# A change to a kernel

A Trainium2 kernel in Tile for eight cores. Each change is traced through the code before it is run; then its result is given, and at the end why.

## The inputs

From the reference program:

~~~python
kernel_name = 'mk_hybrid_d1_jaxref_r4_0f8b5d'
~~~

The reference program's inputs, by name, type and shape, before any split over the cores:

~~~text
L0_attn_a_x: bfloat16 [1, 2048, 512]
L0_attn_a_q_kernel: bfloat16 [512, 512]
L0_attn_a_k_kernel: bfloat16 [512, 128]
L0_attn_a_v_kernel: bfloat16 [512, 128]
L0_attn_a_out_kernel: bfloat16 [512, 512]
L0_attn_b_W_in: bfloat16 [512, 2096]
L0_attn_b_conv_w: bfloat16 [1056, 4]
L0_attn_b_conv_b: bfloat16 [1056]
L0_attn_b_A_log: bfloat16 [16]
L0_attn_b_D_skip: bfloat16 [16]
L0_attn_b_dt_bias: bfloat16 [16]
L0_attn_b_norm_w: bfloat16 [1024]
L0_attn_b_W_out: bfloat16 [1024, 512]
L0_ffn_gate_w: bfloat16 [1408, 512]
L0_ffn_up_w: bfloat16 [1408, 512]
L0_ffn_down_w: bfloat16 [512, 1408]
L0_ffn_gate_s: bfloat16 [1408]
L0_ffn_up_s: bfloat16 [1408]
L0_ffn_down_s: bfloat16 [512]
~~~

## The kernel

This version passes the check below. Parts that the changes do not touch are left out, as marked.

~~~python
import numpy as np
import concourse.bass as bass
from concourse import mybir
BF = mybir.dt.bfloat16
F32 = mybir.dt.float32
I32 = mybir.dt.int32
AF = mybir.ActivationFunctionType
ALU = mybir.AluOpType
AX = mybir.AxisListType
ALLCORES = ("core_a", "core_b", "hbm")
GRP = [list(range(8))]
NI = 11
def input_shard_spec():
    return {"L0_attn_a_x": (None, ALLCORES, None)}
def _tables():
    import ml_dtypes
    p = np.arange(128)
    ident = np.eye(128)
    t1 = (p[:, None] > p[None, :]).astype(np.float32)
    t2 = (p[:, None] <= p[None, :]).astype(np.float32)
    bd = ((p[:, None] // 16) == (np.arange(512)[None, :] // 64)).astype(np.float32)
    ones = np.ones((128, 128))
# ... lines 23 to 38 left out
def kernel(tc, ins, outs):
    nc = tc.nc
    V, S, T, G = nc.vector, nc.scalar, nc.tensor, nc.gpsimd
# ... lines 42 to 49 left out
    with ExitStack() as es:
        P = es.enter_context(tc.sbuf_pool(name="pp", bufs=1))
        W = es.enter_context(tc.sbuf_pool(name="ww", bufs=2))
        def pt(shape, dt, name):
            return P.tile(shape, dt, name=name)
        def wt(shape, dt, name, bufs=None):
            return W.tile(shape, dt, name=name, tag=name, **({} if bufs is None else {"bufs": bufs}))
        P0P = tc.sbuf_pool(name="p0s", bufs=1)
        P0 = P0P.__enter__()
        def w0(shape, dt, name):
            return P0.tile(shape, dt, name=name, tag=name, bufs=2)
        def p0t(shape, dt, name):
            return P0.tile(shape, dt, name=name)
# ... lines 63 to 69 left out
        ident = cst[:, 0:128]
        T1 = cst[:, 128:256]
        T2 = cst[:, 256:384]
        ones = cst[:, 384:512]
        bdm = cst[:, 512:1024]
        wqkv = p0t([128, 4, 768], BF, "wqkv")
# ... lines 76 to 101 left out
        nw = pt([128, 8], BF, "nw")
        with nc.allow_non_contiguous_dma(reason="small parameter loads"):
            for a in range(2):
                o = pid * 128 + 384 * a
# ... lines 106 to 112 left out
            nc.sync.dma_start(out=cw[:], in_=ins["L0_attn_b_conv_w"][0:1024, :].rearrange("(k p) w -> p k w", p=128))
            nc.sync.dma_start(out=cwB[:], in_=ins["L0_attn_b_conv_w"][1024:1040, :].unsqueeze(0).to_broadcast([8, 16, 4]))
            nc.sync.dma_start(out=cwC[:], in_=ins["L0_attn_b_conv_w"][1040:1056, :].unsqueeze(0).to_broadcast([8, 16, 4]))
            nc.sync.dma_start(out=cbr[:], in_=ins["L0_attn_b_conv_b"].rearrange("(o c) -> o c", o=1))
            nc.sync.dma_start(out=dtb[:], in_=ins["L0_attn_b_dt_bias"].rearrange("(o c) -> o c", o=1))
            nc.sync.dma_start(
                out=alog[:], in_=ins["L0_attn_b_A_log"].rearrange("(o c) -> o c", o=1).to_broadcast([128, 16])
            )
            for e in range(2):
                nc.sync.dma_start(
                    out=dsk[64 * e : 64 * e + 64, :],
                    in_=ins["L0_attn_b_D_skip"].rearrange("(k e) -> e k", e=2)[e : e + 1, :].to_broadcast([64, 8]),
                )
            nc.sync.dma_start(out=nw[:], in_=ins["L0_attn_b_norm_w"].rearrange("(k p) -> p k", p=128))
        eps = pt([128, 2], F32, "eps")
        V.memset(eps[:, 0:1], 1e-5)
        V.memset(eps[:, 1:2], 1e-6)
        def rsq_act(var, n, scale, eps_col, name):
            l = wt([128, n], F32, name + "_l")
            S.activation(l[:], var, AF.Ln, bias=eps[:, eps_col : eps_col + 1], scale=scale)
            r = wt([128, n], F32, name + "_r")
            S.activation(r[:], l[:], AF.Exp, scale=-0.5)
            return r
        def rsq_newton(var, eps_v, name):
            v = wt([128, 1], F32, name + "_v")
            V.tensor_scalar(v[:], var, eps_v, None, op0=ALU.add)
            yi = wt([128, 1], I32, name + "_i")
            V.tensor_scalar(yi[:], v[:].bitcast(I32), 1, None, op0=ALU.logical_shift_right)
            y = wt([128, 1], F32, name + "_y0")
            V.tensor_scalar(y[:].bitcast(I32), yi[:], -1, 1597463007, op0=ALU.mult, op1=ALU.add)
            hv = wt([128, 1], F32, name + "_hv")
            V.tensor_scalar(hv[:], v[:], -0.5, None, op0=ALU.mult)
            for it in range(3):
                a = wt([128, 1], F32, f"{name}_a{it}")
                V.scalar_tensor_tensor(a[:], y[:], hv[:], y[:], op0=ALU.mult, op1=ALU.mult)
                y2 = wt([128, 1], F32, f"{name}_y{it + 1}")
                V.scalar_tensor_tensor(y2[:], a[:], 1.5, y[:], op0=ALU.add, op1=ALU.mult)
                y = y2
            return y
        def layernorm_gen(src, dst, bank, fast=False, wait=0):
            st = wt([128, 6], F32, "bst")
# ... lines 154 to 162 left out
            for _ in range(wait):
                yield
            tp = bank(BF)
            for k in range(4):
                T.transpose(tp[:, 128 * k : 128 * k + 128], xn[:, 128 * k : 128 * k + 128], ident)
            V.tensor_copy(dst, tp[:, 0:512].rearrange("p (k t) -> p k t", k=4))
        def layernorm_T(src, dst, bank, fast=False):
            for _ in layernorm_gen(src, dst, bank, fast):
                pass
        def rsq(var, scale, eps_col, name):
            return rsq_act(var, 1, scale, eps_col, name)
        KVW = 256 + 2 * 136
        send = p0t([128, KVW], BF, "send")
        vsend = send[:, 256:KVW].rearrange("p (c g d) -> p c g d", c=2, g=4)
        V.memset(send[:, 256:KVW], 1.0)
        kv = pt([128, 8, KVW], BF, "kv")
        qT = pt([128, 2, 2, 4, 128], BF, "qT")
        PSA = tc.psum_pool(name="pa", bufs=1)
        pa = PSA.__enter__()
        def sptile():
            return pa.tile([128, 2, 512], F32, name="sp", tag="sp", bufs=3)
        def mbank(dt=F32):
            if dt == F32:
                return pa.tile([128, 512], F32, name="mb", tag="mb")
            return pa.tile([128, 1024], BF, name="mb16", tag="mb")
        with tc.manual_schedule(engines={mybir.EngineType.PE, mybir.EngineType.Activation}):
# ... lines 189 to 191 left out
            V.memset(wz[:], 0.0)
            wm = mbank()
            for _ in range(10):
                T.matmul(wm[:], lhsT=wz[:, 0:128], rhs=wz[:], start=True, stop=True)
            pk = spa[:, 0, :].rearrange("p (h c) -> p h c", h=2)
            pkt = spa[:, 1, :]
            pq = [spc[:, h, :] for h in range(2)]
            tps = [spb[:, h, :].bitcast(BF) for h in range(2)]
            lns = [layernorm_gen(xt[:, h, :], xnT1[:, h], lambda dt, h=h: tps[h], fast=True, wait=1) for h in range(2)]
            for h in range(2):
                next(lns[h])
# ... lines 203 to 216 left out
            kb = P0.tile([128, 2, 4, 2, 16], BF, name="kb")
            V.tensor_copy(kb[:].rearrange("p h g b c -> p h (g b c)"), pk[:, :, 0:128])
            kr = P0.tile([128, 2, 64], BF, name="kr")
            V.tensor_tensor(kr[:], rope[:], rk[:].unsqueeze(2).to_broadcast([128, 2, 64]), op=ALU.mult)
            ka = P0.tile([128, 2, 4, 32], BF, name="ka")
            kbb = P0.tile([128, 2, 4, 2, 16], BF, name="kbb")
            V.tensor_tensor(ka[:], kb[:].rearrange("p h g b c -> p h g (b c)"), kr[:, :, 0:32].unsqueeze(2).to_broadcast([128, 2, 4, 32]), op=ALU.mult)
            for e in range(2):
                V.tensor_tensor(kbb[:, :, :, e, :], kb[:, :, :, 1 - e, :], kr[:, :, 32 + 16 * e : 48 + 16 * e].unsqueeze(2).to_broadcast([128, 2, 4, 16]), op=ALU.mult)
            kf = P0.tile([128, 2, 128], BF, name="kf")
            V.tensor_tensor(kf[:].rearrange("p h c -> p (h c)"), ka[:].rearrange("p h g d -> p (h g d)"), kbb[:].rearrange("p h g b c -> p (h g b c)"), op=ALU.add)
            for h in range(2):
                S.activation(vsend[:, h, :, 0:32], pk[:, h, 128:256].rearrange("p (g d) -> p g d", g=4), AF.Copy)
            for h in range(2):
                for u in range(2):
                    T.matmul(
                        pkt[64 * h : 64 * h + 64, 128 * u : 128 * u + 128],
                        lhsT=kf[:, h, 64 * u : 64 * u + 64],
                        rhs=ident,
                        start=True,
                        stop=True,
                        tile_position=(0, 64 * h),
                        skip_group_check=True,
                    )
            V.tensor_copy(send[:, 0:256], pkt[:, 0:256])
            with tc.collective(replica_groups=GRP, shared_outs=[kv[:]], sems=1) as cc:
                (rs,) = cc.sems
                inc = cc.remote_dma_broadcast_einops(kv[:], send[:], remote_sem=rs, repeat="R p c -> S p R c")
                cc.wait_inc(rs, inc, acquire=[kv[:]])
            with nc.allow_non_contiguous_dma(reason="weight loads"):
                for w_, src in (
                    (wo, ins["L0_attn_a_out_kernel"].rearrange("(k p) n -> p k n", p=128)),
                    (win, ins["L0_attn_b_W_in"].rearrange("(k p) n -> p k n", p=128)),
                    (wout, ins["L0_attn_b_W_out"].rearrange("(k p) n -> p k n", p=128)),
                ):
                    G.tensor_copy(w_[0:1, 0, 0:1], kv[0:1, 0, 0:1])
                    nc.sync.dma_start(out=w_[:], in_=src)
            def q_start(h):
                sq = w0([128, 512], BF, "sqq")
                S.activation(sq[:], pq[h], AF.Square, accum_out=ssq[:, h : h + 1])
                rq = rsq_act(ssq[:, h : h + 1], 1, 1.0 / 512, 1, "rmsq")
                b = w0([128, 16, 2, 16], BF, "bq")
                S.activation(b[:].rearrange("p a b c -> p (a b c)"), pq[h], AF.Copy)
                return b, rq
            def q_finish(h, b, rq):
                rr = w0([128, 64], BF, "rrq")
                V.tensor_scalar(rr[:], rope[:, h, :], rq[:], None, op0=ALU.mult)
                a = w0([128, 16, 32], BF, "aq")
                bb = w0([128, 16, 2, 16], BF, "bbq")
                V.tensor_tensor(a[:], b[:].rearrange("p a b c -> p a (b c)"), rr[:, 0:32].unsqueeze(1).to_broadcast([128, 16, 32]), op=ALU.mult)
                for e in range(2):
                    V.tensor_tensor(bb[:, :, e, :], b[:, :, 1 - e, :], rr[:, 32 + 16 * e : 48 + 16 * e].unsqueeze(1).to_broadcast([128, 16, 16]), op=ALU.mult)
                f = pt([128, 2, 4, 2, 32], BF, f"fq{h}")
                for u in range(2):
                    V.tensor_tensor(
                        f[:, u].rearrange("p j e d -> p e j d"),
                        a[:].rearrange("p (u e j) d -> p u e j d", u=2, e=2)[:, u],
                        bb[:].rearrange("p (u e j) b c -> p u e j (b c)", u=2, e=2)[:, u],
                        op=ALU.add,
                    )
                yield
                for u in range(2):
                    pt_ = mbank()
                    for j in range(4):
                        for c in range(2):
                            T.matmul(
                                pt_[64 * c : 64 * c + 64, 128 * j : 128 * j + 128],
                                lhsT=f[:, u, j].rearrange("p e d -> p (e d)"),
                                rhs=ident,
                                start=True,
                                stop=True,
                                tile_position=(0, 64 * c),
                                skip_group_check=True,
                            )
                    V.tensor_copy(qT[:, h, u].rearrange("p j t -> p (j t)"), pt_[:])
                    yield
            q0 = q_start(0)
            for k in range(4):
                T.matmul(pq[1], lhsT=xnT1[:, 1, k, :], rhs=wqkv[:, k, 0:512], start=(k == 0), stop=(k == 3))
            for _ in q_finish(0, *q0):
                pass
            q1 = q_finish(1, *q_start(1))
            next(q1)
            S.preload_act_table_set("exp_and_others")
        f32s = pt([128, 64], F32, "f32s")
        def f32copy(off, src, n):
            V.tensor_copy(f32s[:, off : off + n], src)
            return f32s[:, off : off + n]
        P0P.__exit__(None, None, None)
        LATE = es.enter_context(tc.sbuf_pool(name="late", bufs=1, reuse_waits="tile"))
        def lt_(shape, dt, name):
            return LATE.tile(shape, dt, name=name)
        diag = lt_([128, 8, 4, 128], BF, "diag")
        wsend = diag[:].rearrange("p k w t -> p (k w t)")[:, 0:3072].rearrange("p (a n c) -> p a n c", a=2, n=3)
        WA = [pt([128, 8, 3, 512], BF, f"WA{a}") for a in range(2)]
        def weights():
            gsf = f32copy(0, gs[:], 2)
            usf = f32copy(2, us[:], 2)
            dsf = f32copy(4, dsc[:], 4)
            for a in range(2):
                V.tensor_scalar(gw[:, a, :], gw[:, a, :], gsf[:, a : a + 1], None, op0=ALU.mult)
                V.tensor_scalar(uw[:, a, :], uw[:, a, :], usf[:, a : a + 1], None, op0=ALU.mult)
                for k in range(4):
                    V.tensor_scalar(dw[:, a, k, :], dw[:, a, k, :], dsf[:, k : k + 1], None, op0=ALU.mult)
                yield
                tp = mbank(BF)
                for k in range(4):
                    T.transpose(tp[:, 128 * k : 128 * k + 128], gw[:, a, 128 * k : 128 * k + 128], ident)
                    T.transpose(tp[:, 512 + 128 * k : 640 + 128 * k], uw[:, a, 128 * k : 128 * k + 128], ident)
                V.tensor_copy(wsend[:, a, 0:2, :].rearrange("p n c -> p (n c)"), tp[:])
                yield
                tp = mbank(BF)
                for k in range(4):
                    T.transpose(tp[:, 128 * k : 128 * k + 128], dw[:, a, k, :], ident)
                V.tensor_copy(wsend[:, a, 2, :], tp[:, 0:512])
                yield
                with tc.collective(replica_groups=GRP, shared_outs=[WA[a][:]], sems=1) as cc:
                    (rs,) = cc.sems
                    ov = WA[a][:].rearrange("p r n c -> p r (n c)")
                    inc = cc.remote_dma_broadcast_einops(ov, wsend[:, a].rearrange("p n c -> p (n c)"), remote_sem=rs, repeat="R p c -> S p R c")
                    cc.wait_inc(rs, inc, acquire=[WA[a][:]])
        def unit(n):
            return (0, n) if n < 8 else (1, n - 3)
        def gT(k, n):
            a, r = unit(n)
            return WA[a][:, r, 0, 128 * k : 128 * k + 128]
        def uT(k, n):
            a, r = unit(n)
            return WA[a][:, r, 1, 128 * k : 128 * k + 128]
        def dT(n):
            a, r = unit(n)
            return WA[a][:, r, 2, :]
        encT = pt([128, 2, 4, 128], BF, "encT")
        SC = float(1.0 / np.sqrt(np.float32(32.0)))
        pending = []
        cur = [mbank]
        def anybank(dt=F32):
            return cur[0](dt)
        def attention():
            def scores(h, u, r):
                sp = [sptile() for _ in range(2)]
                for c in range(2):
                    for e in range(2):
                        o = 64 * c + 32 * e
                        T.matmul(
                            sp[c][:, e, :],
                            lhsT=kv[o : o + 32, r, 128 * u : 128 * u + 128],
                            rhs=qT[o : o + 32, h, u].rearrange("p j t -> p (j t)"),
                            start=True,
                            stop=True,
                            tile_position=(o, 0),
                        )
                return sp
            steps = [(h, u, r) for h in range(2) for u in range(2) for r in range(8)]
            nxt = scores(*steps[0])
            for i, (h, u, r) in enumerate(steps):
                sp = nxt
                if r == 0:
                    acc = pa.tile([128, 8, 34], F32, name="acc", tag="acc")
                prs = []
                for c in range(2):
                    pr = wt([128, 2, 512], BF, "pr", bufs=4)
                    S.activation(pr[:], sp[c][:], AF.Exp, scale=SC)
                    prs.append(pr)
                if i + 1 < len(steps):
                    nxt = scores(*steps[i + 1])
                def pv(c, prs=prs, acc=acc, u=u, r=r):
                    for e in range(2):
                        for j in range(4):
                            o = 256 + 136 * c + 34 * (2 * u + e)
                            T.matmul(
                                acc[:, 4 * e + j, 0:33],
                                lhsT=prs[c][:, e, 128 * j : 128 * j + 128],
                                rhs=kv[:, r, o : o + 33],
                                start=(r == 0 and c == 0 and e == 0 and j == 0),
                                stop=(r == 7 and c == 1 and e == 1 and j == 3),
                                skip_group_check=True,
                            )
                pv(0)
                yield
                pv(1)
                if r == 7:
                    rcp = wt([128, 8], F32, "rcp")
                    V.reciprocal(rcp[:], acc[:, :, 32])
                    enc = wt([128, 8, 32], BF, "enc")
                    V.tensor_tensor(enc[:], acc[:, :, 0:32], rcp[:].unsqueeze(2).to_broadcast([128, 8, 32]), op=ALU.mult)
                    def finish(enc=enc, u=u, h=h):
                        tp = anybank(BF)
                        ev = enc[:].rearrange("p a b -> p (a b)")
                        for e in range(2):
                            T.transpose(tp[:, 128 * e : 128 * e + 128], ev[:, 128 * e : 128 * e + 128], ident)
                        V.tensor_copy(encT[:, h, 2 * u : 2 * u + 2, :], tp[:, 0:256].rearrange("p (e t) -> p e t", e=2))
                    pending.append(finish)
        A = pt([128, 16], F32, "A")
        winBC = pt([128, 4, 2, 8, 16], BF, "winBC")
        cbz = pt([128, 1280], BF, "cbz")
        dtz = pt([128, 16], BF, "dtz")
        diagB = lt_([128, 4, 128], BF, "diagB")
        diagC = lt_([128, 4, 128], BF, "diagC")
        diagD = lt_([128, 8, 128], BF, "diagD")
        zs = lt_([128, 8, 256], BF, "zs")
        xpre = lt_([128, 10, 259], BF, "xpre")
        cwf = pt([128, 40], F32, "cwf")
        bwz = lt_([128, 2, 2, 8, 128], BF, "bwz")
        def weights_b():
            G.memset(cbz[:], 0.0)
            G.memset(dtz[:], 0.0)
            G.tensor_copy(cbz[0:1, 0:1024], cbr[:, 0:1024])
            G.tensor_copy(dtz[0:1, :], dtb[:])
            for m in range(2):
                o = 2048 + 16 * m
                G.tensor_copy(winBC[:, :, m], win[:, :, o : o + 16].unsqueeze(2).to_broadcast([128, 4, 8, 16]))
                o = 1024 + 16 * m
                G.tensor_copy(
                    cbz[0:1, 1024 + 128 * m : 1152 + 128 * m].rearrange("p (a b) -> p a b", a=8),
                    cbr[:, o : o + 16].unsqueeze(1).to_broadcast([1, 8, 16]),
                )
            for c in range(2):
                G.memset(bwz[:, c], 0.0)
            yield
            G.tensor_copy(cwf[:, 0:32], cw[:].rearrange("p k w -> p (k w)"))
            G.tensor_copy(cwf[:, 32:36], cwB[:])
            G.tensor_copy(cwf[:, 36:40], cwC[:])
            for k in range(8):
                for w in range(4):
                    G.tensor_scalar(diag[:, k, w, :], ident, cwf[:, 4 * k + w : 4 * k + w + 1], None, op0=ALU.mult)
                yield
            for w in range(4):
                G.tensor_scalar(diagB[:, w, :], ident, cwf[:, 32 + w : 33 + w], None, op0=ALU.mult)
                G.tensor_scalar(diagC[:, w, :], ident, cwf[:, 36 + w : 37 + w], None, op0=ALU.mult)
            G.tensor_copy(f32s[:, 26:34], dsk[:])
            G.tensor_copy(f32s[:, 34:42], nw[:])
            dskf, nwf = f32s[:, 26:34], f32s[:, 34:42]
            yield
            for k in range(8):
                G.tensor_scalar(diagD[:, k, :], ident, dskf[:, k : k + 1], None, op0=ALU.mult)
                G.tensor_scalar(wout[:, k, :], wout[:, k, :], nwf[:, k : k + 1], None, op0=ALU.mult)
                yield
            al = wt([128, 16], F32, "al")
            G.tensor_scalar(al[:], alog[:], 87.0, None, op0=ALU.min)
            ae = wt([128, 16], F32, "ae")
            S.activation(ae[:], al[:], AF.Exp)
            G.tensor_scalar(A[:], ae[:], -1.0, None, op0=ALU.mult)
            yield
        x3 = x1
        xn3T = pt([128, 4, 259], BF, "xn3T")
        def ffn(xin, h, xout, bank, tanh=False, fast=False, ship=None):
            xT = wt([128, 4, 128], BF, "fxT")
            yield from layernorm_gen(xin, xT[:], bank, fast=fast, wait=3 if tanh else 0)
            yield
            if not tanh and ship is None:
                S.preload_act_table_set("silu_and_others")
            hid = wt([128, NI, 128], BF, "hid")
            sg = wt([128, NI, 128], BF, "sg", bufs=1)
            step = 3 if tanh else 4
            for n0 in range(0, NI, step):
# ... lines 473 to 480 left out
                if tanh:
                    gb = wt([128, 384], BF, "gb")
                    V.tensor_copy(gb[:, 0:w], pg[:, 0:w])
                    yield
                    th = wt([128, 384], BF, "th")
                    S.activation(th[:, 0:w], gb[:, 0:w], AF.Tanh, scale=0.5)
                    hg_ = wt([128, 384], BF, "hgt")
                    V.tensor_scalar(hg_[:, 0:w], th[:, 0:w], 0.5, 0.5, op0=ALU.mult, op1=ALU.add)
                    V.tensor_tensor(sgv, hg_[:, 0:w], gb[:, 0:w], op=ALU.mult)
                else:
# ... lines 491 to 496 left out
                V.tensor_tensor(hid[:, n0:n1, :].rearrange("p n t -> p (n t)"), sgv, pu[:, 0:w], op=ALU.mult)
                yield
            if not tanh and ship is None:
                S.preload_act_table_set("natural_log_exp_and_others")
            if tanh:
                yield "down"
            if ship is not None:
                for a in (0, 256):
                    po = bank()
                    for n in range(NI):
                        T.matmul(po[:, 0:256], lhsT=hid[:, n, :], rhs=dT(n)[:, a : a + 256], start=(n == 0), stop=(n == NI - 1))
                    V.tensor_tensor(xout[:, a : a + 256], xin[:, a : a + 256], po[:, 0:256], op=ALU.add)
                    ship(a, a + 256)
                return
            po = bank()
            for n in range(NI):
                T.matmul(po[:], lhsT=hid[:, n, :], rhs=dT(n), start=(n == 0), stop=(n == NI - 1))
                if tanh and n % 3 == 2:
                    yield True
            if tanh:
                yield "add"
            V.tensor_tensor(xout, xin, po[:], op=ALU.add)
            yield
        def chain1(h, bank, tanh=False):
            po = bank()
            for j in range(4):
                T.matmul(po[:], lhsT=encT[:, h, j, :], rhs=wo[:, j, :], start=(j == 0), stop=(j == 3))
                if tanh and j == 1:
                    yield True
            V.tensor_tensor(x1[:, h, :], xt[:, h, :], po[:], op=ALU.add)
            yield
            yield from ffn(x1[:, h, :], h, x2[:, h, :], bank, tanh=tanh, fast=not tanh)
            yield from layernorm_gen(x2[:, h, :], xn3T[:, :, 3 + 128 * h : 131 + 128 * h], bank, fast=not tanh, wait=3 if tanh else 0)
            yield
        def run(gen):
            for _ in gen:
                pass
        actorder = es.enter_context(tc.manual_schedule(engines={mybir.EngineType.Activation}))
        with tc.manual_schedule(engines={mybir.EngineType.PE}):
            holding = state = False
            def first_side():
                yield from q1
                yield from weights()
            side = first_side()
            for i, _ in enumerate(attention()):
                if not holding:
                    while pending:
                        pending.pop(0)()
                if i == 13:
                    run(side)
                    run(weights_b())
                if i == 17:
                    side = chain1(0, anybank, tanh=True)
                if i != 16 and not (state == "down" and i > 27):
                    state = next(side, False)
                    if state == "down" and i <= 27:
                        state = next(side, False)
                    holding = state is True
        PSA.__exit__(None, None, None)
        PSB = tc.psum_pool(name="pb", bufs=8)
        pb = PSB.__enter__()
        def bank(dt=F32):
            if dt == F32:
                return pb.tile([128, 512], F32, name="xb", tag="xb")
            return pb.tile([128, 1024], BF, name="xb16", tag="xb")
        cur[0] = bank
        def warm(n):
            wmt = bank()
            for _ in range(n):
                T.matmul(wmt[:], lhsT=ident, rhs=cst[:, 0:512], start=True, stop=True)
        def ln_xn(src, newton=False):
            st = wt([128, 6], F32, "bst")
            V.bn_stats(st[:], src)
            mv = wt([128, 2], F32, "bmv")
            V.bn_aggr(mv[:], st[:])
            r = rsq_newton(mv[:, 1:2], 1e-5, "lnn") if newton else rsq_act(mv[:, 1:2], 1, 1.0, 0, "lnr")
            xn = wt([128, 512], BF, "xn")
            V.tensor_scalar(xn[:], src, mv[:, 0:1], r[:], op0=ALU.subtract, op1=ALU.mult)
            return xn
        def ln_T(xn, dst):
            tp = bank(BF)
            for k in range(4):
                T.transpose(tp[:, 128 * k : 128 * k + 128], xn[:, 128 * k : 128 * k + 128], ident)
            V.tensor_copy(dst, tp[:, 0:512].rearrange("p (k t) -> p k t", k=4))
        def gates(xT, hid, n0):
            n1 = min(NI, n0 + 4)
            w = (n1 - n0) * 128
            pg, pu = bank(), bank()
            for wT, pp in ((gT, pg), (uT, pu)):
                for n in range(n0, n1):
                    o = 128 * (n - n0)
                    for k in range(4):
                        T.matmul(pp[:, o : o + 128], lhsT=wT(k, n), rhs=xT[:, k, :], start=(k == 0), stop=(k == 3))
            sg = wt([128, 512], BF, "sgt")
            S.activation(sg[:, 0:w], pg[:, 0:w], AF.Silu)
            V.tensor_tensor(hid[:, n0:n1, :].rearrange("p n t -> p (n t)"), sg[:, 0:w], pu[:, 0:w], op=ALU.mult)
        with tc.manual_schedule(engines={mybir.EngineType.PE}):
            while pending:
                pending.pop(0)()
            S.preload_act_table_set("natural_log_exp_and_others")
            hs = pt([128, 4, 3], BF, "hs")
            hg = pt([128, 9, 12], BF, "hg")
            V.memset(hg[:, 0, :], 0.0)
            xs = lt_([128, 10, 256], BF, "xs")
            xdt = lt_([128, 2, 1024], BF, "xdt")
            xT_ = lt_([128, 2, 1024], BF, "xT_")
            dtA = pt([128, 2, 16], BF, "dtA")
            dtR = pt([128, 2, 16, 16], BF, "dtR")
            ecum = pt([128, 2, 2, 128], BF, "ecum")
            cp = pt([128, 2, 2, 128], BF, "cp")
            tot = pt([128, 2, 2], F32, "tot")
            etot = pt([128, 2, 2], F32, "etot")
            S0 = pt([128, 2, 2, 64], F32, "S0")
            Mt = kv[:].rearrange("p r c -> p (r c)")[:, 0:4096].rearrange("p (c h t) -> p c h t", c=2, h=16)
            gath = win[:].rearrange("p k n -> p (k n)")[:, 0:8192].rearrange("p (r n c) -> p r n c", r=8, n=2)
            osend = encT[:].rearrange("p h k t -> p h (k t)")
            Hb = qT[:].rearrange("p h u j t -> p h u (j t)")
            def inx(h, q, eng):
                c0 = 3 + 128 * h
                px = bank()
                nm = 4 if q < 2 else 2
                for m in range(nm):
                    for k in range(4):
                        if q < 2:
                            o = 1024 + 128 * (4 * q + m)
                            lt = win[:, k, o : o + 128]
                        else:
                            lt = winBC[:, k, m].rearrange("p a b -> p (a b)")
                        T.matmul(px[:, 128 * m : 128 * m + 128], lhsT=lt, rhs=xn3T[:, k, c0 : c0 + 128], start=(k == 0), stop=(k == 3))
                dst = xpre[:, 4 * q : 4 * q + nm, c0 : c0 + 128]
                src = px[:, 0 : 128 * nm].rearrange("p (m t) -> p m t", m=nm)
                if eng is V:
                    V.tensor_copy(dst, src)
                else:
                    return lambda: S.activation(dst, src, AF.Copy)
            def inz(h, q):
                c0 = 3 + 128 * h
                pz = bank()
                for m in range(4):
                    n = 4 * q + m
                    for k in range(4):
                        T.matmul(pz[:, 128 * m : 128 * m + 128], lhsT=win[:, k, 128 * n : 128 * n + 128], rhs=xn3T[:, k, c0 : c0 + 128], start=(k == 0), stop=(k == 3))
                return lambda: S.activation(zs[:, 4 * q : 4 * q + 4, 128 * h : 128 * h + 128], pz[:].rearrange("p (m t) -> p m t", m=4), AF.Silu)
            def conv(h, q):
                t0 = 128 * h
                pc = bank()
                nm = 4 if q < 2 else 2
                for i in range(nm):
                    m = 4 * q + i
                    o = 128 * i
                    for w in range(4):
                        dg = diag[:, m, w, :] if m < 8 else (diagB if m == 8 else diagC)[:, w, :]
                        T.matmul(pc[:, o : o + 128], lhsT=dg, rhs=xpre[:, m, t0 + w : t0 + w + 128], start=(w == 0), stop=False)
                    T.matmul(pc[:, o : o + 128], lhsT=cbz[:, 128 * m : 128 * m + 128], rhs=ones, start=False, stop=True)
                return lambda: S.activation(xs[:, 4 * q : 4 * q + nm, t0 : t0 + 128], pc[:, 0 : 128 * nm].rearrange("p (m t) -> p m t", m=nm), AF.Silu)
            po = bank()
            for j in range(4):
                T.matmul(po[:], lhsT=encT[:, 1, j, :], rhs=wo[:, j, :], start=(j == 0), stop=(j == 3))
            V.tensor_tensor(x1[:, 1, :], xt[:, 1, :], po[:], op=ALU.add)
            xn2 = ln_xn(x1[:, 1, :])
            S.preload_act_table_set("silu_and_others")
            while True:
                state = next(side, None)
                if state == "add":
                    break
            fx = wt([128, 4, 128], BF, "fxT")
# ... lines 663 to 665 left out
            gates(fx, hid, 0)
            xn3a = ln_xn(x2[:, 0, :], newton=True)
            gates(fx, hid, 4)
            ln_T(xn3a, xn3T[:, :, 3:131])
# ... lines 670 to 672 left out
            for n in range(NI):
                T.matmul(po[:], lhsT=hid[:, n, :], rhs=dT(n), start=(n == 0), stop=(n == NI - 1))
            V.tensor_tensor(x2[:, 1, :], x1[:, 1, :], po[:], op=ALU.add)
            xn3b = ln_xn(x2[:, 1, :])
            evs = [inx(0, q, S) for q in (2, 0, 1)]
# ... lines 678 to 680 left out
            V.tensor_copy(hs[:], xn3T[:, :, 256:259])
            with tc.collective(replica_groups=GRP, shared_outs=[hg[:, 1:9, :]], sems=1) as cc:
                (rs,) = cc.sems
                inc = cc.remote_dma_broadcast_einops(hg[:, 1:9, :], hs[:].rearrange("p k t -> p (k t)"), remote_sem=rs, repeat="R p c -> S p R c")
                cc.wait_inc(rs, inc, acquire=[hg[:, 1:9, :]])
            pd = bank()
            for c in range(2):
                for k in range(4):
                    T.matmul(pd[:, 16 * c : 16 * c + 16], lhsT=xn3T[:, k, 3 + 128 * c : 131 + 128 * c], rhs=win[:, k, 2080:2096], start=(k == 0), stop=False)
                T.matmul(pd[:, 16 * c : 16 * c + 16], lhsT=ones, rhs=dtz[:], start=False, stop=True)
            ab = wt([128, 32], F32, "ab")
            mx = wt([128, 32], F32, "mx")
            V.tensor_scalar(mx[:], pd[:, 0:32], 0.0, None, op0=ALU.max)
            V.scalar_tensor_tensor(ab[:], pd[:, 0:32], 0.0, mx[:], op0=ALU.min, op1=ALU.subtract)
            e1 = wt([128, 32], F32, "e1")
            S.activation(e1[:], ab[:], AF.Exp)
            l1 = wt([128, 32], F32, "l1")
            S.activation(l1[:], e1[:], AF.Ln, bias=1.0)
            dt = pt([128, 2, 16], F32, "dt")
            V.tensor_tensor(dt[:].rearrange("p c h -> p (c h)"), mx[:], l1[:], op=ALU.add)
            da = wt([128, 2, 16], F32, "da")
            V.tensor_tensor(da[:], dt[:], A[:].unsqueeze(1).to_broadcast([128, 2, 16]), op=ALU.mult)
            V.tensor_scalar(dtA[:], da[:], -104.0, None, op0=ALU.max)
            V.tensor_copy(dtR[:], dtA[:].unsqueeze(3).to_broadcast([128, 2, 16, 16]))
            t1a = WA[1][:, 0:3].rearrange("p r n c -> p (r n c)")[:, 0:4096].rearrange("p (i m t) -> p i m t", i=8, m=4)
            def decay_in(c, q, eng):
                eng.tensor_tensor(t1a[:, 4 * c + q], T1.unsqueeze(1).to_broadcast([128, 4, 128]), dtA[:, c, 4 * q : 4 * q + 4].unsqueeze(2).to_broadcast([128, 4, 128]), op=ALU.mult)
            def decay(c, q):
                pl = bank()
                for m in range(4):
                    T.matmul(pl[:, 128 * m : 128 * m + 128], lhsT=t1a[:, 4 * c + q, m, :], rhs=T2, start=True, stop=True)
                S.activation(Mt[:, c, 4 * q : 4 * q + 4, :].rearrange("p m t -> p (m t)"), pl[:], AF.Exp)
            dq = [(1, q) for q in range(4)] + [(0, q) for q in range(4)]
            for i_ in (0, 2, 4, 6):
# ... lines 715 to 719 left out
            pf = bank()
            T.matmul(pf[:, 0:32], lhsT=T1, rhs=dtA[:].rearrange("p c h -> p (c h)"), start=True, stop=True)
            ef = wt([128, 32], F32, "ef")
            S.activation(ef[:], pf[:, 0:32], AF.Exp)
            wv = pt([128, 2, 16], F32, "wv")
            V.tensor_tensor(wv[:].rearrange("p c h -> p (c h)"), ef[:], dt[:].rearrange("p c h -> p (c h)"), op=ALU.mult)
            pcu = bank()
            for c in range(2):
                for g in range(2):
                    o = 256 * c + 128 * g
                    T.matmul(pcu[:, o : o + 128], lhsT=dtR[:, c, 8 * g : 8 * g + 8, :].rearrange("p a b -> p (a b)"), rhs=T2, start=True, stop=True)
            S.activation(ecum[:].rearrange("p c g t -> p (c g t)"), pcu[:], AF.Exp)
            V.tensor_copy(tot[:], pcu[:].rearrange("p (c g t) -> p c g t", c=2, g=2)[:, :, :, 127])
            S.activation(etot[:], tot[:], AF.Exp)
            decay(*dq[0])
            decay(*dq[1])
# ... lines 736 to 738 left out
            decay(*dq[4])
            convs.append(conv(1, 1))
            for i_ in (5, 6, 7):
                decay(*dq[i_])
# ... lines 743 to 757 left out
            def state_T(c):
                tsl = slice(128 * c, 128 * c + 128)
                tb = bank(BF)
                T.transpose(tb[:, 0:128], xs[:, 8, tsl], ident)
                bt = wt([128, 16], BF, "bt")
                V.tensor_copy(bt[:], tb[:, 0:16])
                for g in range(2):
                    dst = bwz[:, c, g].rearrange("p h m -> p (h m)")
                    dst = bass.AP(dst.tensor, dst.offset, [list(dst.ap[0]), [144, 8], [1, 16]])
                    V.tensor_tensor(dst, bt[:].unsqueeze(1).to_broadcast([128, 8, 16]), wv[:, c, 8 * g : 8 * g + 8].unsqueeze(2).to_broadcast([128, 8, 16]), op=ALU.mult)
                tp = bank(BF)
                for k in range(8):
                    T.transpose(tp[:, 128 * k : 128 * k + 128], xs[:, k, tsl], ident)
                V.tensor_copy(xT_[:, c, :], tp[:])
            def state_mm(c):
                pst = bank()
                for g in range(2):
                    for hh in range(8):
                        T.matmul(pst[:, 64 * g : 64 * g + 64], lhsT=bwz[:, c, g, hh, :], rhs=xT_[:, c, 512 * g + 64 * hh : 512 * g + 64 * hh + 64], start=(hh == 0), stop=(hh == 7))
                V.tensor_copy(S0[:, c], pst[:, 0:128].rearrange("p (g q) -> p g q", g=2))
                hq = "p (h q) -> p h q"
                G.tensor_tensor(xdt[:, c, :].rearrange(hq, h=16), xT_[:, c, :].rearrange(hq, h=16), dt[:, c].unsqueeze(2).to_broadcast([128, 16, 64]), op=ALU.mult)
            def mask(c):
                tsl = slice(128 * c, 128 * c + 128)
                pg = bank()
                T.matmul(pg[:, 0:128], lhsT=xs[0:16, 8, tsl], rhs=xs[0:16, 9, tsl], start=True, stop=True)
                gm = wt([128, 128], BF, "gm")
                V.tensor_tensor(gm[:], pg[:, 0:128], T2, op=ALU.mult)
                V.tensor_tensor(cp[:, c], ecum[:, c], xs[:, 9, tsl].unsqueeze(1).to_broadcast([128, 2, 128]), op=ALU.mult)
                return gm
# ... lines 788 to 822 left out
            H = pt([128, 2, 2, 64], BF, "H")
# ... lines 824 to 854 left out
            def inter(c, b, py):
                for m in range(4):
                    T.matmul(py[:, 128 * m : 128 * m + 128], lhsT=Hb[:, c, b, 128 * m : 128 * m + 128], rhs=cp[:, c, b, :], start=False, stop=(m == 3), skip_group_check=True)
# ... lines 858 to 917 left out
~~~

## The check

Each version is built for the chip and then run in the instruction-level simulator with its race detector on. The run must end, and the outputs must be finite and agree with the reference within bounds. A version can fail by a data race, a semaphore race, a deadlock, NaN or inf, wrong values, a read of memory that it has not written, or a refusal by the build. The simulator fills memory that was never written with NaN and refuses most reads of bytes that still belong to an earlier tile. Tile gives a tile its slot at its first write; tiles of one tag take their slots in the order in which the code first writes them, while other ready work may be reordered; a deadlock over slots is found when the kernel is built.

## Change 1, to the kernel above

~~~diff
--- before.py
+++ after.py
@@ -251,6 +251,7 @@
                 ):
                     G.tensor_copy(w_[0:1, 0, 0:1], kv[0:1, 0, 0:1])
                     nc.sync.dma_start(out=w_[:], in_=src)
+            fqs = []
             def q_start(h):
                 sq = w0([128, 512], BF, "sqq")
                 S.activation(sq[:], pq[h], AF.Square, accum_out=ssq[:, h : h + 1])
@@ -267,6 +268,7 @@
                 for e in range(2):
                     V.tensor_tensor(bb[:, :, e, :], b[:, :, 1 - e, :], rr[:, 32 + 16 * e : 48 + 16 * e].unsqueeze(1).to_broadcast([128, 16, 16]), op=ALU.mult)
                 f = pt([128, 2, 4, 2, 32], BF, f"fq{h}")
+                fqs.append(f)
                 for u in range(2):
                     V.tensor_tensor(
                         f[:, u].rearrange("p j e d -> p e j d"),
@@ -352,6 +354,67 @@
         cur = [mbank]
         def anybank(dt=F32):
             return cur[0](dt)
+        LIM = 400.0
+        xs = lt_([128, 10, 256], BF, "xs")
+        enc_true = xs[:].rearrange("p m t -> p (m t)")[:, 0:1024].rearrange("p (h n d) -> p h n d", h=2, n=16)
+        flag = pt([128, 1], I32, "flag")
+        def guard_check():
+            G.memset(enc_true, 0.0)
+            nsq = wt([128, 2, 16], F32, "nsq", bufs=1)
+            for h in range(2):
+                sqf = WA[1][:, h, 0, :]
+                fv = fqs[h][:].rearrange("p u j e d -> p (u j e d)")
+                V.tensor_tensor(sqf, fv, fv, op=ALU.mult)
+                V.tensor_reduce(nsq[:, h], sqf.rearrange("p (n d) -> p n d", d=32), axis=AX.X, op=ALU.add)
+                yield
+            nm = wt([128, 1], F32, "nsqm", bufs=1)
+            V.tensor_reduce(nm[:], nsq[:].rearrange("p h n -> p (h n)"), axis=AX.X, op=ALU.max)
+            ind = wt([128, 1], BF, "nind", bufs=1)
+            V.tensor_scalar(ind[:], nm[:], LIM, None, op0=ALU.is_gt)
+            yield
+            pc = mbank()
+            T.matmul(pc[:, 0:1], lhsT=ones, rhs=ind[:], start=True, stop=True)
+            V.tensor_scalar(flag[:], pc[:, 0:1], 0.5, None, op0=ALU.is_gt)
+            yield
+        def true_max_rows():
+            pf_ = WA[1][:, 0:2].rearrange("p r n c -> p (r n c)")
+            prob = pf_[:, 0:2048]
+            probT = WA[1][:, 2:4].rearrange("p r n c -> p (r n c)")[:, 0:2048].rearrange("p (s t) -> p s t", s=16)
+            for h in range(2):
+                for hd in range(16):
+                    u, e, j = hd // 8, (hd // 4) % 2, hd % 4
+                    def logits(k):
+                        o, r0 = 64 * (k // 2) + 32 * e, 4 * (k % 2)
+                        ps = mbank()
+                        T.matmul(
+                            ps[:].rearrange("p (r s) -> p r s", r=4),
+                            lhsT=qT[o : o + 32, h, u, j, :],
+                            rhs=kv[o : o + 32, r0 : r0 + 4, 128 * u : 128 * u + 128],
+                            start=True,
+                            stop=True,
+                            tile_position=(o, 0),
+                        )
+                        return ps
+                    m4 = wt([128, 4], F32, "tm4", bufs=1)
+                    for k in range(4):
+                        V.tensor_reduce(m4[:, k : k + 1], logits(k)[:], axis=AX.X, op=ALU.max)
+                    nm = wt([128, 1], F32, "tnm", bufs=1)
+                    V.tensor_reduce(nm[:], m4[:], axis=AX.X, op=ALU.max)
+                    V.tensor_scalar(nm[:], nm[:], -SC, None, op0=ALU.mult)
+                    for k in range(4):
+                        S.activation(prob[:, 512 * k : 512 * k + 512], logits(k)[:], AF.Exp, scale=SC, bias=nm[:])
+                    for k in range(2):
+                        tp = mbank(BF)
+                        for i in range(8):
+                            T.transpose(tp[:, 128 * i : 128 * i + 128], prob[:, 1024 * k + 128 * i : 1024 * k + 128 * i + 128], ident)
+                        V.tensor_copy(probT[:, 8 * k : 8 * k + 8, :].rearrange("p s t -> p (s t)"), tp[:])
+                    pv = mbank()
+                    for k in range(16):
+                        o = 256 + 136 * (k // 8) + 34 * (2 * u + e)
+                        T.matmul(pv[:, 0:33], lhsT=probT[:, k, :], rhs=kv[:, k % 8, o : o + 33], start=(k == 0), stop=(k == 15))
+                    rc = wt([128, 1], F32, "trc", bufs=1)
+                    V.reciprocal(rc[:], pv[:, 32:33])
+                    V.tensor_scalar(enc_true[:, h, hd, :], pv[:, 0:32], rc[:], None, op0=ALU.mult)
         def attention():
             def scores(h, u, r):
                 sp = [sptile() for _ in range(2)]
@@ -400,6 +463,11 @@
                     V.reciprocal(rcp[:], acc[:, :, 32])
                     enc = wt([128, 8, 32], BF, "enc")
                     V.tensor_tensor(enc[:], acc[:, :, 0:32], rcp[:].unsqueeze(2).to_broadcast([128, 8, 32]), op=ALU.mult)
+                    V.copy_predicated(
+                        enc[:].rearrange("p a b -> p (a b)"),
+                        flag[:].to_broadcast([128, 256]),
+                        enc_true[:, h, 8 * u : 8 * u + 8, :].rearrange("p a b -> p (a b)"),
+                    )
                     def finish(enc=enc, u=u, h=h):
                         tp = anybank(BF)
                         ev = enc[:].rearrange("p a b -> p (a b)")
@@ -536,13 +604,18 @@
             holding = state = False
             def first_side():
                 yield from q1
+                yield from guard_check()
                 yield from weights()
             side = first_side()
             for i, _ in enumerate(attention()):
                 if not holding:
                     while pending:
                         pending.pop(0)()
-                if i == 13:
+                if i == 5:
+                    flagged = nc.values_load(flag[0:1, 0:1], min_val=0, max_val=1)
+                    with tc.If(flagged > 0):
+                        true_max_rows()
+                if i == 14:
                     run(side)
                     run(weights_b())
                 if i == 17:
@@ -597,7 +670,6 @@
             hs = pt([128, 4, 3], BF, "hs")
             hg = pt([128, 9, 12], BF, "hg")
             V.memset(hg[:, 0, :], 0.0)
-            xs = lt_([128, 10, 256], BF, "xs")
             xdt = lt_([128, 2, 1024], BF, "xdt")
             xT_ = lt_([128, 2, 1024], BF, "xT_")
             dtA = pt([128, 2, 16], BF, "dtA")
~~~

### Trace

1. The diff, hunk by hunk.
   - `fqs = []` and `fqs.append(f)`: keep handles to the two `fq{h}` tiles in pool `pp`, [128, 2, 4, 2, 32] BF.
   - New block: moves `xs` earlier in the LATE pool, with `enc_true` as a view of its first 1024 columns. It adds `flag` ([128, 1] I32, pool `pp`), `guard_check` (a generator using `WA[1]`, `nsq`, `nsqm`, `nind` and tag `mb`) and `true_max_rows` (`WA[1]`, tag `mb`, tags `tm4`, `tnm`, `trc`).
   - `attention`: adds `V.copy_predicated` on `enc`, with mask `flag` and data `enc_true`.
   - `first_side`: puts `guard_check` between `q1` and `weights`. The driver gets an `i == 5` branch with `nc.values_load(flag[0:1, 0:1], ...)` and `tc.If`; `i == 13` becomes `i == 14`.
   - The later `xs = lt_(...)` is removed.

2. `fqs`. `q_finish(0, ...)` runs to its end and `next(q1)` runs `q_finish(1, ...)` to its first `yield`, which stands after the adds into `f`. Both tiles are therefore appended and written before `attention()` starts, in order h = 0, 1. Each row is 2·4·2·32 = 512 elements, matching `WA[1][:, h, 0, :]`. Pool `pp` stays open after `P0P.__exit__`, so the tiles outlive P0. This hunk closes.

3. `xs` and `enc_true`. `xs` has 10·256 = 2560 columns; 1024 = 2·16·32 fits the view. `G.memset(enc_true, 0.0)` writes every byte that `copy_predicated` later reads. GpSimd touches SBUF only here. Writes of `xs` after the attention loop come from `conv`; they follow the last `enc_true` read at i = 31, and Tile orders such a write after the read. The old allocation is removed, so one tile of that name remains.

4. Steps of the side generator. `q_finish` yields once after `f`, then once for each `u`, three yields in all. `next(q1)` consumed the first. Two remain when `first_side` takes over `q1`. `guard_check` yields inside `for h in range(2)` (two), once after `ind`, and once after the write of `flag`: four yields.

5. Driver order. `attention()` yields once per step, at the `yield` between `pv(0)` and `pv(1)`, so i runs from 0 to 31. In the body, the `i == 5` branch stands above `state = next(side, False)`. The second `next` needs `state == "down"`, which neither `q1` nor `guard_check` yields. So the side advances exactly once per i, at the bottom of the body:
   - i = 0: `q1`, u = 0, transposes to `qT[:, 1, 0]`.
   - i = 1: `q1`, u = 1.
   - i = 2: `q1` ends; `guard_check` starts: memset, h = 0 squares and reduce.
   - i = 3: h = 1 squares and reduce.
   - i = 4: `nm`, `ind`.
   - i = 5: first `nc.values_load(flag[0:1, 0:1], ...)` with the `If`, then `next(side)` runs the matmul into `pc` and `V.tensor_scalar(flag[:], pc[:, 0:1], 0.5, None, op0=ALU.is_gt)`.

6. Question: does anything write `flag` before the load at i = 5? The only lines naming it are its allocation, that `tensor_scalar`, the `values_load` and the `copy_predicated`. There is no memset of it. The allocation writes nothing, and a tile receives its slot only at its first write.
   In traced order the load precedes the sole write. Tile derives read-after-write edges from the order in which the code accesses a tile, so the load gains no edge from a later write; the later write would instead have to follow the read. No reordering can legitimately supply the value.

7. Could `holding` shift this count? `holding = state is True` only gates the `pending` pops; it does not gate `next(side)`. At i = 5 the test `i != 16 and not (state == "down" and i > 27)` is true, as for i = 0 to 4. Could `run(side)` have driven the generator earlier? That stands under `i == 14`. The count holds: the load is one trip too early, and it reads bytes that were never written.

8. `copy_predicated` on its own. It first executes with r = 7, after the `yield` of step 7, when the driver has already finished the i = 7 body. `flag` was written at i = 5, so this read is covered. The mask is [128, 1] broadcast to 256; `enc` and the `enc_true` slice have 8·32 = 256 columns, both BF in SBUF from partition 0. No fault of order appears here.

9. `guard_check` operands. The squares and `tensor_reduce` run on VectorE over the free dimension. `ones` as stationary [128, 128] with `ind` [128, 1] gives one PSUM column, a count on every partition. GpSimd does not read `pc`; VectorE does, writing I32 to SBUF. `WA[1][:, 0:2, 0]` is written before it is read. Its collective for a = 1 comes later through `weights`, and declares `WA[1][:]` in `shared_outs`.

10. `true_max_rows`, in case it were entered. Indexing: `k` in 0 to 3 gives c = k // 2 and r from 4·(k % 2), so column blocks are c-major, matching `k // 8` and `k % 8` in the PV loop. `qT` for h = 1 was filled at i = 0 and 1, before this point.
    Banks: `sp` takes three tiles of two banks, `mb` one and `acc` one, eight in total. Each `logits(k)` result is consumed before the next one is requested, so the single `mb` slot rotates. `prob` is written over 2048 columns and `probT` over 2048 of rows 2 and 3; neither overlaps the other.
    A further consequence of the early load is that a nonzero garbage value could take this branch while `nind` is still being summed.

11. The move from `i == 13` to `i == 14`. With four more side yields, `weights` begins when `guard_check` ends at i = 6. Its six yields span i = 6 to 11, and its tail runs at i = 12 with the a = 1 collective. `run(side)` at 14 finds it exhausted. `weights_b` then writes `diag`, whose bytes `wsend` sent, and the a = 1 send was traced at i = 12. No new fault is visible in this order.

12. Weighing. Steps 5 to 7 establish a certain fault: on every schedule `values_load` reads `flag[0:1, 0:1]` before its only write. It is met in the sixth trip, ahead of any use of the result. The simulator would see never-written bytes, or Tile would find a read of a tile with no slot yet. The latter could surface as a build refusal, the main alternative; garbage failing the 0 to 1 range is another face of the same read. Forecast: the version fails on a read of never-written memory.

Verdict before the run: it reads memory that it has not written, or goes out of bounds (chance of passing: 5 in 100).

### Result

The version read memory that it had not written, or went out of bounds.

~~~text
concourse.bass_interp.WorkerFailure: Worker process crashed during simulation: 1 (exit code 1), 2 (exit code 1), 3 (exit code 1), 4 (exit code 1), 5 (exit code 1), 6 (exit code 1), 7 (exit code 1), 8 (exit code 1)
Worker 1 raised RuntimeError: Attempt to read data for sbuf tensor flag_342 (id: 76) accessed memory that's uninitialized
(The other workers' errors are in this exception's `raised`, and on stderr.)
~~~

## Trying a fix

Steps 5 to 7 found this fault. The message's sbuf tensor `flag_342` is `flag`, still uninitialized when `values_load` at `i == 5` reads it. Its only write follows in that trip's `next(side, False)`; the load has to stand one trip later.

~~~diff
--- before.py
+++ after.py
@@ -612,5 +612,5 @@
                     while pending:
                         pending.pop(0)()
-                if i == 5:
+                if i == 6:
                     flagged = nc.values_load(flag[0:1, 0:1], min_val=0, max_val=1)
                     with tc.If(flagged > 0):
~~~

At `i == 6` the load follows the write of `flag` made at the bottom of trip 5, so Tile orders it after that write. `enc_true` is still ready before the first `V.copy_predicated`, which follows the body of trip 7. `weights` starts after the branch, and the `WA[1]` collective stays at trip 12. The space is unchanged. The remaining risk is a fault in the `If` or in the moved `xs` that the early stop hid. Chance of passing: 84 in 100.

The patched version passed the check.

The run confirms that the load at `i == 6` follows the write and that the build accepts it; the patched version was not run on a chip. It cures the fault, adds no order beyond need and gives up nothing of the change. Whether `true_max_rows` was entered is not shown. "has to stand one trip later" is too strict: by the code, `i == 7` also fits before the first `V.copy_predicated`.

## Why change 1 failed

Tile orders a read behind the writes traced before it; a write traced later supplies nothing. Before the change no `flag` existed, so these lines had no such read.

A chip (not run) would branch on whatever those bytes of SBUF hold. If they read zero while the squared norm exceeds `LIM`, `copy_predicated` later copies zeros from `enc_true`: real harm, though inputs below the limit would not show it.

The trace in hindsight. Steps 5 to 7 decided it and hold.

Step 10 is false in "while `nind` is still being summed": `ind` is complete at i = 4, and its summing matmul is traced after the `If`, so the sum has not begun there.

Step 12's doubt about a build refusal is settled: the build went through and the simulator refused the read. The pass of the patched version supports the closures of steps 3, 8, 9 and 11 as far as the simulator goes; it does not show whether the branch was entered, so the body that step 10 reads is not proven. That `conv` is the only writer of `xs` after the attention loop, as step 3 suggests, cannot be checked in full, because lines after the attention loop are left out.

To carry over. When a generator that is advanced once per loop trip produces a flag, count its yields to the trip that traces the write, and check that a runtime load of the flag stands after that `next` in code order.
